# A change to a kernel

A Trainium2 kernel in raw Bass. Each change is traced through the code before it is run; then its result is given, and at the end why.

## The inputs

From the reference program:

~~~python
kernel_name = 'mk_audio_tower_d1_tok_audfeat512_r4_9bf9b0'
~~~

The reference program's inputs, by name, type and shape:

~~~text
x: float32 [32, 256, 64]
L0_tok_kernel: float32 [9, 64, 128]
L0_tok_bias: float32 [128]
L0_attn_in_proj_w: float32 [128, 644]
L0_attn_conv_w: float32 [384, 1, 4]
L0_attn_conv_b: float32 [384]
L0_attn_dt_bias: float32 [4]
L0_attn_A_log: float32 [4]
L0_attn_D_skip: float32 [4]
L0_attn_norm_w: float32 [256]
L0_attn_out_proj_w: float32 [256, 128]
L0_ffn_ln_in_g: float32 [128]
L0_ffn_ln_in_b: float32 [128]
L0_ffn_router_w: float32 [128, 16]
L0_ffn_router_b: float32 [16]
L0_ffn_ew1: float32 [16, 128, 512]
L0_ffn_eb1: float32 [16, 512]
L0_ffn_ew2: float32 [16, 512, 128]
L0_ffn_eb2: float32 [16, 128]
L0_ffn_sw1: float32 [128, 256]
L0_ffn_sb1: float32 [256]
L0_ffn_sw2: float32 [256, 128]
L0_ffn_sb2: float32 [128]
L0_ffn_ff_ln_g: float32 [128]
L0_ffn_ff_ln_b: float32 [128]
L0_ffn_ff_w1: float32 [128, 512]
L0_ffn_ff_b1: float32 [512]
L0_ffn_ff_w2: float32 [512, 128]
L0_ffn_ff_b2: float32 [128]
~~~

## The kernel

This version passes the check below. Parts that the changes do not touch are left out, as marked.

~~~python
import concourse.bass as bass
from concourse import mybir
from collections import namedtuple
from contextlib import ExitStack
Unit = namedtuple("Unit", "u n q")
def rounds(eng, first, last, turn, stops):
    at = first
    for r in sorted(stops) + [last]:
        if r > at:
            with eng.Fori(at, r) as i:
                turn(i)
        if r in stops:
# ... lines 13 to 53 left out
def later(eng, counter, value):
    if not isinstance(value, int) or value > 0:
        eng.wait_ge(counter, value)
def audio_tower(nc, x2, tok_kernel, tok_bias, in_proj, conv_w, conv_b, dt_bias, A_log, D_skip, norm_w,
# ... lines 58 to 70 left out
    UNITS = SEQS // 2
    NCH = 2 * SEQS
    UT = 2 * L
    NH, HD, NS = 4, 64, 64
# ... lines 75 to 107 left out
    with ctx:
# ... lines 109 to 126 left out
        a_neg = sb("a_neg", [CH, 4, NH])
# ... lines 128 to 255 left out
        uu = take(CH, 16)
# ... lines 257 to 261 left out
        tt = take(CH, 16)
# ... lines 263 to 265 left out
        dA = nab
# ... lines 267 to 349 left out
        psum = ctx.enter_context(nc.psum_tensor("psum", [128, 8, 512], fp32))
        chain_count = {}
        def link(eng, counter, ins):
            chain_count[counter.name] = chain_count.get(counter.name, 0) + 1
            ins.then_inc(counter, 1)
            eng.wait_ge(counter, chain_count[counter.name])
# ... lines 356 to 362 left out
        zeros_ready = sem("zeros_ready")
        pool_turns = sem("pool_turns")
        bands_ready = sem("bands_ready")
        squares_ready = sem("squares_ready")
        row_squares_ready = sem("row_squares_ready")
        windows_ready = sem("windows_ready")
        wsq_ready = sem("wsq_ready")
        ident_ready = sem("ident_ready")
        consts_ready = sem("consts_ready")
        states_ready = sem("states_ready")
        warm = sem("warm")
        scale_ready = sem("scale_ready")
        splits_ready = sem("splits_ready")
        wnorm_ready = sem("wnorm_ready")
        folded = sem("folded")
        tokw_padded = sem("tokw_padded")
        hi_ready = sem("hi_ready")
        splits = [(tokw, [v[:, :, :] for v in tokw2]), (w_in, [v[:, :] for v in w_in2]), (w_tap, [v[:, :, :] for v in w_tap2])]
        def part_of(n):
            return slice(n * NCH // XPARTS, (n + 1) * NCH // XPARTS)
        def parts_at(t):
            return [t + 1] if t + 1 < XPARTS else []
        def rows(v, parts):
# ... lines 386 to 394 stand in the diff
                 "diff_ready gate_ready late_load first_load tails_filled counted table_ready")
        s = {n: sem("a_" + n) for n in names.split()}
# ... lines 397 to 402 stand in the diff
        def at(t, lag):
            return t - lag if 0 <= t - lag < UNITS else None
        def routed(t):
            return ROUTE_AT.index(t) if t in ROUTE_AT else None
        def chosen(t):
            return [m for m in range(len(GROUPS) - 1) if t == GROUPS[m][-1] + 3]
        def routed_before(t):
            return len([m for m in ROUTE_AT if m < t])
        def group_of(u):
            return [u in g for g in GROUPS].index(True)
        def rows_of(u):
            return slice(4 * F * u, 4 * F * (u + 1))
        XROW, EOFF, FOFF = 0, 256, 512
        names = "xT_psum hT_ready w1_ready up_psum eh_ready down_psum yo_ready"
        X = namedtuple("X", names)(*[sem("x_" + n) for n in names.split()])
        x_here = [sem(f"x_here{q}") for q in range(8)]
        y_stored = [sem(f"y_stored{q}") for q in range(8)]
        names = ("y0 y1 mixed ve_ready rs_ready fh_ready fhT_psum fh_hi fhT_ready "
                 "up_psum up_used down_psum rest_ready out_ready st0 st1 w_parts bias_parts")
        D = namedtuple("D", names)(*[sem("d_" + n) for n in names.split()])
        y_here = (D.y0, D.y1)
        stored = (D.st0, D.st1)
        with nc.Block() as block:
            x2t = x2.rearrange("(n p) c -> p n c", p=128)
            @block.sync
            def _(sp):
# ... lines 429 to 443 left out
                for dst, src in ((cb[:, :], conv_b),
                                 (cw_bc[:, :], conv_w[256 * KC:384 * KC].rearrange("(p k) -> p k", k=KC)),
                                 (dtb[:, :], rows(dt_bias, CH)), (a_log[:, :], rows(A_log, CH)),
                                 (d_col[0:64, :], rows(D_skip[0:4:2], 64)),
                                 (d_col[64:128, :], rows(D_skip[1:4:2], 64)), (nw[:, :], norm_w),
                                 (w_out, out_proj.rearrange("(c p) f -> p c f", p=128))):
                    with nc.allow_non_contiguous_dma(reason="small vectors"):
                        sp.dma_start(dst, src).then_inc(ld_ssm, 16)
                load(1)
                for n in range(1, XPARTS):
                    all_tokens(n)
                for dst, src in ((lng[:, :], ln_g), (lnb[:, :], ln_b), (rw[:, :], router_w),
                                 (rb[:, :], rows(router_b, CH)), (w_s1[:, :], sw1), (b_s1[:, :], sb1),
                                 (w_s2[:, :, :], sw2.rearrange("(c p) f -> p c f", p=128)),
                                 (b_s2[:, :], rows(sb2, CH)), (fg[:, :], ffg),
                                 (fbb[:, :], ffb), (w_f1[:, :], fw1), (b_f1[:, :], fb1),
                                 (w_f2[:, :, :], fw2.rearrange("(c p) f -> p c f", p=128)),
                                 (b_f2[:, :], rows(fb2, CH)), (b_e1[:, :], eb1)):
                    with nc.allow_non_contiguous_dma(reason="small vectors"):
                        sp.dma_start(dst, src).then_inc(ld_ffn, 16)
                sp.wait_ge(zeros_ready, 1)
                for n in range(SPARE):
# ... lines 466 to 482 stand in the diff
                                         rows(dec_rows_of[b % 2, n].rearrange("r t -> (r t)"), p1 - p0)
                                         .rearrange("p o t -> p (o t)"))\
                                .then_inc(db_here[n], 16)
                for t in range(UNITS + 1):
                    if t + 2 < UNITS: load(t + 2)
                    if t >= 1: decays_out(t - 1); decays_in(t - 1)
                w1v = w1.rearrange("p (e h) -> p e h", e=E)
                def first_layers(e0, e1, loaded):
                    sp.dma_start(w1v[:, e0:e1, 0:DH], ew1[e0:e1].rearrange("e d h -> d e h")).then_inc(loaded, 16)
                    sp.dma_start(w1v[:, e0:e1, DH + NF:EW], rows(eb2[e0:e1].rearrange("e f -> (e f)"), 128)
                                 .rearrange("p o (e f) -> p (o e) f", f=F)).then_inc(loaded, 16)
                sp.wait_ge(S.ip_ready, 4 * UNITS)
                sp.wait_ge(S.pd_ready, UNITS)
                sp.dma_start(w2.rearrange("p (n d) -> p n d", d=F),
                             ew2.rearrange("e h d -> (e h) d").rearrange("(n p) d -> p n d", p=128))\
                    .then_inc(S.late_load, 16)
                sp.wait_ge(S.pr_ready, UNITS - 1)
                first_layers(LATE, E, S.late_load)
                sp.wait_ge(S.pr_ready, UNITS)
                first_layers(LAST_FREE, LATE, S.late_load)
                sp.wait_ge(S.po_used, UNITS)
                first_layers(0, LAST_FREE, S.first_load)
# ... lines 505 to 560 left out
                for t in range(UNITS + 4):
                    if t + 2 < UNITS: results_in(t + 2)
                    if t >= 4: store(t - 4)
                for q in range(2):
                    sp.wait_ge(stored[q], 32 * (UNITS // 2))
            @block.tensor
            def _(pe):
                def product(o, stationary, moving, start, stop):
                    nc.tensor.matmul(o, stationary[0], moving[0], start=start, stop=False)
                    nc.tensor.matmul(o, stationary[0], moving[1], start=False, stop=False)
                    return nc.tensor.matmul(o, stationary[1], moving[0], start=False, stop=stop)
                def x_transposes(a):
                    if a == 0:
                        pe.wait_ge(ident_ready, 1)
                    pe.wait_ge(x_in[a % 2], 16 * (a // 2 + 1))
                    later(pe, S.hnT_ready, a)
                    for j in range(4):
                        last = nc.tensor.transpose(psum[:, 0, j * 128:(j + 1) * 128], xin[a % 2][:, j, :],
                                                   ident[:, :])
                    last.then_inc(S.xT_psum, 1)
                def windows(n):
                    pe.wait_ge(row_squares_ready, n + 1)
                    if n == 0:
# ... lines 584 to 589 stand in the diff
                    for c in range(2):
                        for j in range(2):
                            last = nc.tensor.matmul(home[:, c * k:(c + 1) * k],
                                                    band[:, 2 * j + c, :], sqv[:, j, :],
                                                    start=(j == 0), stop=(j == 1))
                    last.then_inc(windows_ready, 1)
                def conv(a, b):
                    pe.wait_ge(S.xT_ready, a + 1)
                    if a == 0:
                        pe.wait_ge(splits_ready, 1)
                    if b is not None:
                        pe.wait_ge(S.dtu_ready, b + 1)
                    for k in range(5):
                        if a == 0 and k == 3:
                            windows(0)
                        last = product(psum[:, 1, 0:UT], [v[:, k, :] for v in tokw2],
                                       [v[:, :, 2 * k:2 * k + L] for v in xT2], k == 0, k == 4)
                    last.then_inc(S.convT_psum, 1)
                def conv_rows(a):
                    pe.wait_ge(S.cT_ready, a + 1)
                    for j in range(4):
                        last = nc.tensor.transpose(psum[0:CH, 1, j * F:(j + 1) * F], cT[:, j * CH:(j + 1) * CH],
                                                   ident[:, :])
# ... lines 613 to 622 left out
                def dt_projection(b, t):
# ... lines 624 to 626 left out
                    later(pe, S.dect_copied, b)
# ... lines 628 to 633 left out
                def bc_projection(b):
                    later(pe, S.ip_used, 4 * b)
                    product(psum[:, 3, 0:UT], [v[:, 512:640] for v in w_in2],
                            [v[:, :, PADL:] for v in hnT2[b % 2]], True, True).then_inc(S.bc_psum, 1)
                def projection(b, k, d):
                    what, part, bank = chunks[k]
                    if k == 0:
                        later(pe, S.ip_used, 4 * b - 2)
                        if d is not None:
                            later(pe, S.up_used, 2 * d - 1)
                    if k == 1:
                        pe.wait_ge(S.ip_used, 4 * b + 1)
                    if k == 2:
                        pe.wait_ge(S.bc_used, b + 1)
                    if k == 3:
                        pe.wait_ge(S.ip_used, 4 * b + 3)
                        if d is not None:
                            pe.wait_ge(S.up_used, 2 * d + 2)
                    o = psum[:, bank, 0:UT]
                    if what == "z":
                        last = product(o, [v[:, part * 128:(part + 1) * 128] for v in w_in2],
                                       [v[:, :, PADL:] for v in hnT2[b % 2]], True, True)
                    else:
                        for w in range(KC):
                            last = product(o, [v[:, w, part * 128:(part + 1) * 128] for v in w_tap2],
                                           [v[:, :, w:w + L] for v in hnT2[b % 2]], w == 0, w == KC - 1)
                    last.then_inc(S.ip_ready, 1)
                def x_rows(b):
                    pe.wait_ge(S.ip_used, 4 * b + 2)
                    later(pe, S.xd_ready, b)
                    for j in range(4):
                        for k in range(2):
                            col = j * DI + k * 128
                            last = nc.tensor.transpose(psum[0:CH, 5 + col // 512,
                                                            col % 512:col % 512 + 128],
                                                       XT[b % 2][:, k, j * CH:(j + 1) * CH], ident[:, :])
                    last.then_inc(S.px_ready, 1)
                def scores(c, n):
# ... lines 672 to 676 left out
                    pe.wait_ge(S.bct_ready, c + 1)
# ... lines 678 to 680 left out
                    nc.tensor.matmul(psum[0:CH, 4, L:L + CH], BT[c % 2][:, t0 + CH:t0 + L],
                                     CT[c % 2][:, t0 + CH:t0 + L], start=True, stop=True)\
                        .then_inc(S.g_ready, 1)
                def dec_rows(b, a):
                    pe.wait_ge(S.dec_ready, b + 1)
                    if a is not None:
                        pe.wait_ge(S.tanh_done, a + 1)
                    nc.tensor.transpose(psum[0:16, 1, 0:CH], dec[b % 2].rearrange("p j h -> p (j h)"),
                                        ident[0:CH, 0:CH]).then_inc(S.dect_psum, 1)
                def mix(c, n):
                    w = 2 * c + n
                    pe.wait_ge(S.m_ready, w + 1)
                    pe.wait_ge(S.xd_ready, c + 1)
                    if w == 0:
                        pe.wait_ge(wsq_ready, 1)
                    if n == 0:
                        later(pe, S.po_used, c)
# ... lines 698 to 755 left out
                def shared_down(d, a, b):
# ... lines 757 to 766 left out
                    if b is not None:
                        pe.wait_ge(S.dect_copied, b + 1)
# ... lines 769 to 799 left out
                        last = nc.tensor.transpose(psum[0:1, 1, k * 128:(k + 1) * 128], entry[:, k:k + 1], ident[:, :])
                    last.then_inc(S.entry_psum, 1)
                for t in range(STEPS):
                    a, b, c, d = at(t, 0), at(t, 1), at(t, 2), at(t, 3)
                    m = routed(t)
                    if b == 0:
                        pe.wait_ge(splits_ready, 3)
                        pe.wait_ge(consts_ready, 1)
                    if 0 < t <= XPARTS - 1:
                        pe.wait_ge(wsq_ready, t + 1)
                    if b is not None: dt_projection(b, t); bc_projection(b)
                    if c is not None: scores(c, 0)
                    if a is not None: x_transposes(a)
                    if b is not None: projection(b, 0, d)
                    if a is not None: conv(a, b)
                    if c is not None: mix(c, 0)
                    if a is not None: conv_rows(a)
                    if c is not None: scores(c, 1)
                    if d is not None: hh_transposes(d, a, t)
                    if b is not None: projection(b, 1, None)
                    if m is not None: ranks(m, d)
                    if t == COUNT_AT:
                        pe.wait_ge(S.hhT_ready, d + 1)
# ... lines 823 to 829 stand in the diff
                    if d is not None: shared_up(d, b)
                    if d == UNITS - 1: ranks(len(GROUPS) - 1, d)
                    if c is not None: mix(c, 1)
                    if b is not None: projection(b, 3, d)
                    if d is not None: shared_down(d, a, b)
                    for n in parts_at(t): windows(n)
                    if a is not None: hn_transposes(a, d, t)
                    if c is not None: output(c)
                    if c is not None: row_sums(c)
                def expert_block(a, b, c):
                    if b:
                        pe.wait_ge(X.w1_ready, b.u + 1)
                        pe.wait_ge(X.hT_ready, b.u + 1)
                        later(pe, X.eh_ready, b.u - 1)
                        for k in range(NF):
                            last = nc.tensor.matmul(psum[:, 2 + b.q % 2, k * 128:(k + 1) * 128],
                                                    w1_blk[b.q % 4][:, k * 128:(k + 1) * 128], hT[b.q % 2],
                                                    start=True, stop=True)
                        last.then_inc(X.up_psum, 1)
                    if c:
                        at = pe.value_load(TABLE[0:1, ds(c.u + FOFF, 1)], min_val=0, max_val=(E - 1) * DH)
                    if a:
                        pe.wait_ge(x_here[a.q], 16 * (a.n + 1))
# ... lines 853 to 870 left out
                pe.wait_ge(S.po_used, UNITS)
# ... lines 872 to 909 left out
            def _(act):
# ... lines 911 to 953 left out
                def silu(b, k):
                    act.wait_ge(S.ip_ready, 4 * b + k + 1)
                    if k == 0:
                        later(act, S.yg_ready, 2 * (b - 1))
                        later(act, S.pr_ready, b - 1)
                    what, part, bank = chunks[k]
                    i = psum[:, bank, 0:UT]
                    if what == "z":
                        nc.scalar.activation(Z[b % 2][:, part, :], i, ACT.Silu).then_inc(S.ip_used, 1)
                    else:
                        nc.scalar.activation(XT[b % 2][:, part, :], i, ACT.Silu, bias=cb[:, part:part + 1])\
                            .then_inc(S.ip_used, 1)
                def bc_begin(b):
                    act.wait_ge(S.bc_psum, b + 1)
                    later(act, S.bct_ready, b)
                    nc.scalar.activation(bc_sum.rearrange("p b t -> p (b t)"), psum[:, 3, 0:UT], ACT.Identity,
                                         scale=cw_bc[:, KC - 1:KC], bias=cb[:, 2:3]).then_inc(S.bc_begun, 1)
                def bc_silu(b):
                    act.wait_ge(S.bc_used, b + 1)
                    i = bc_sum.rearrange("p b t -> p (b t)")
                    nc.scalar.activation(BT[b % 2], i[0:64, :], ACT.Silu)
                    nc.scalar.activation(CT[b % 2], i[64:128, :], ACT.Silu).then_inc(S.bct_ready, 1)
                def square(c, n):
                    act.wait_ge(S.yg_ready, 2 * c + n + 1)
                    nc.scalar.activation(XT[c % 2][:, :, n * L:(n + 1) * L], Yg[:, :, n * L:(n + 1) * L],
                                         ACT.Square).then_inc(S.sq_ready, 1)
                def hhT_copy(d):
                    if d == 0:
                        act.wait_ge(ld_ffn, 16 * 15)
                    act.wait_ge(S.hhT_psum, d + 1)
                    nc.scalar.activation(hhT, psum[:, 0, 0:UT], ACT.Identity, scale=lng[:, 0:1],
                                         bias=lnb[:, 0:1]).then_inc(S.hhT_ready, 1)
                def stage(d):
                    act.wait_ge(S.xst_ready, d + 1)
                    if d < NXS:
                        act.wait_ge(S.st_zeroed, d + 1)
                    nc.scalar.activation(x_st[d % NXS][0:CH, :, :, F].bitcast(i32).rearrange("p j k -> p (j k)"),
                                         row_ids[:, 8 * d:8 * d + 8], ACT.Copy)
                    nc.scalar.activation(x_st[d % NXS][0:CH, :, 1, 0:F], x_st[d % NXS][0:CH, :, 0, 0:F],
# ... lines 993 to 999 stand in the diff
                def shared_silu(d):
                    later(act, S.down_psum, d)
                    for k in range(2):
                        act.wait_ge(S.up_psum, 2 * d + k + 1)
                        nc.scalar.activation(SH[:, k, :], psum[:, 2 + k, 0:UT], ACT.Silu,
                                             bias=b_s1[:, k:k + 1]).then_inc(S.up_used, 1)
                def residual_input(d):
                    act.wait_ge(S.rs8_ready, d + 1)
                    for j in range(4):
                        h = Hb[:, 4 * F * d + j * F:4 * F * d + (j + 1) * F]
                        nc.scalar.activation(h, h, ACT.Identity, scale=r1p[:, 4 * d + j:4 * d + j + 1],
                                             bias=nmr[:, 4 * d + j:4 * d + j + 1])
                def squares(n):
                    act.wait_ge(ld_x[n], 16)
                    nc.scalar.activation(x_sq[:, part_of(n), :], x_all[:, part_of(n), :], ACT.Square)\
                        .then_inc(squares_ready, 1)
                def high_part(n):
                    full, (hi, lo) = splits[n]
                    nc.scalar.activation(hi, full, ACT.Copy).then_inc(hi_ready, 1)
                act.wait_ge(warm, 1)
                nc.scalar.activation(warm_out[:, :], warm_in[:, :], ACT.Silu)
                for t in range(STEPS):
                    a, b, c, d = at(t, 0), at(t, 1), at(t, 2), at(t, 3)
                    if t == 0:
                        act.wait_ge(tokw_padded, 1)
                        act.wait_ge(ld_tok, 32)
                        high_part(0)
                    if b == 0:
                        act.wait_ge(ld_ssm, 16 * 8)
                    if d == 0:
                        act.wait_ge(consts_ready, 1)
                    if b is not None: bc_begin(b)
                    if a is not None: x_copy(a)
                    if t == 0:
                        squares(0)
                        act.wait_ge(ld_proj, 32)
                        high_part(1)
                        act.wait_ge(folded, 1)
                        high_part(2)
                    if b is not None: silu(b, 0)
                    if a is not None: convT_copy(a)
# ... lines 1041 to 1053 stand in the diff
                    if a is not None: hnT_copy(a)
                    if b is not None: silu(b, 3)
                    if d is not None: residual_input(d)
                def act_up(t):
                    act.wait_ge(X.up_psum, t.u + 1)
                    later(act, X.down_psum, t.u - 1)
                    for k in range(NF):
                        last = nc.scalar.activation(EHT[t.q % 2][:, k * 128:(k + 1) * 128],
                                                    psum[:, 2 + t.q % 2, k * 128:(k + 1) * 128],
                                                    ACT.Silu, bias=w1_blk[t.q % 4][:, DH + k:DH + k + 1])
                    last.then_inc(X.eh_ready, 1)
                def gates():
                    act.wait_ge(S.diff_ready, 1)
                    nc.scalar.activation(LG[:, :], LG[:, :], ACT.Exp, scale=1.0 / TEMP)
                    nc.scalar.activation(e2, gsum, ACT.Exp, scale=1.0 / TEMP).then_inc(S.gate_ready, 1)
                streamed(act, act_up, NBLK, 8)
                gates()
                nc.scalar.activation(warm_out[:, :], warm_in[:, :], ACT.Silu)
                def fh_norm(u):
                    act.wait_ge(D.rs_ready, u + 1)
                    later(act, D.fhT_psum, u)
                    for j in range(4):
                        last = nc.scalar.activation(fh[:, j, :], mo[u % 2][:, j, :], ACT.Identity,
# ... lines 1077 to 1096 left out
            def _(pool):
                nc.gpsimd.memset(ident[:, :], 0.0)
                nc.gpsimd.memset(half[:, :], 0.5)
                link(pool, S.pool_link, nc.gpsimd.memset(band, 1.0))
# ... lines 1101 to 1108 left out
                link(pool, S.pool_link, last)
# ... lines 1110 to 1126 left out
                nc.gpsimd.memset(tri[:, :], 0.0)
                link(pool, S.pool_link, nc.gpsimd.iota(iota_i, pattern=[[-1, E]], base=E, channel_multiplier=0))
                nc.gpsimd.tensor_copy(rev_iota[:, :], iota_i)
                link(pool, S.pool_link, nc.gpsimd.iota(iota_r, pattern=[[CAP, E]], base=0, channel_multiplier=0))
                nc.gpsimd.tensor_copy(region[:, :], iota_r)
                link(pool, S.pool_link, nc.gpsimd.iota(iota_b, pattern=[[128, 1]], base=0,
                                                     channel_multiplier=1))
                nc.gpsimd.tensor_copy(block_no[:, :], iota_b)
                nc.gpsimd.iota(row_ids[:, :], pattern=[[1, 2 * NCH]], base=0, channel_multiplier=2 * NCH)
                nc.gpsimd.affine_select(out=diag8, in_=diag8, compare_op=ALU.not_equal, fill=1.0, base=0,
                                        pattern=[[0, 8], [-1, CH]], channel_multiplier=1)
                nc.gpsimd.affine_select(out=tri[:, :], in_=tri[:, :], compare_op=ALU.is_ge, fill=1.0,
                                        base=0, pattern=[[-1, CH]], channel_multiplier=1).then_inc(consts_ready, 1)
                pool.wait_ge(consts_ready, 1)
                def wnorm_of(n):
                    pool.wait_ge(wsq_ready, n + 1)
                    nc.gpsimd.tensor_tensor(wnorm[:, part_of(n)], wsq[:, part_of(n)],
                                            half[0:CH, :].to_broadcast([CH, NCH // XPARTS]), ALU.pow)\
                        .then_inc(wnorm_ready, 1)
                wnorm_of(0)
                pool.wait_ge(ld_ssm, 16 * 8)
                link(pool, S.pool_link, nc.gpsimd.tensor_tensor(a_neg[:, 0, :], euler[0:CH, 0:NH], a_log[:, :],
                                                              ALU.pow))
# ... lines 1150 to 1156 stand in the diff
                    pool.wait_ge(S.tanh_done, a + 1)
                    later(pool, S.h_ready, a)
                    nc.gpsimd.tensor_tensor(v_b.rearrange("p (j f) -> p j f", f=F),
                                            v_t.rearrange("p (j f) -> p j f", f=F),
                                            tokb[:, :].unsqueeze(1).broadcast_to([CH, 4, F]),
                                            ALU.add).then_inc(S.biased, 1)
                def exp_of(b):
                    pool.wait_ge(S.nab_ready, b + 1)
                    nc.gpsimd.tensor_tensor(ee, euler[0:CH, :], nab, ALU.pow).then_inc(S.exp_ready, 1)
                def rstd_of(a):
                    pool.wait_ge(S.stats_ready, a + 1)
                    later(pool, S.hn_ready, a)
                    nc.gpsimd.tensor_scalar(neg[:, :], mv[:, :, 0], -1.0, 0.0, ALU.mult, ALU.add)
                    link(pool, S.pool_link, nc.gpsimd.tensor_tensor(ve, mv[:, :, 1], eps_row[0:CH, 0:4], ALU.add))
                    link(pool, S.pool_link, nc.gpsimd.tensor_tensor(rstd, ve, minus_half[0:CH, 0:4], ALU.pow))
                    nc.gpsimd.tensor_tensor(nmn[:, :], neg[:, :], rstd, ALU.mult).then_inc(S.rstd_ready, 1)
# ... lines 1173 to 1180 stand in the diff
                    pool.wait_ge(S.t_ready, 2 * c + n + 1)
                    if n == 0:
                        pool.wait_ge(S.ip_used, 4 * c + 4)
                    nc.gpsimd.tensor_tensor(Yg[:, :, n * L:(n + 1) * L], Yg[:, :, n * L:(n + 1) * L],
                                            Z[c % 2][:, :, n * L:(n + 1) * L], ALU.mult)\
                        .then_inc(S.yg_ready, 1)
                def rr_of(c):
                    pool.wait_ge(S.ms_ready, c + 1)
                    nc.gpsimd.tensor_tensor(rr, ms, minus_half[0:CH, 0:4], ALU.pow).then_inc(S.rr_ready, 1)
                def rs8_of(c):
                    pool.wait_ge(S.ve8_ready, c + 1)
                    later(pool, S.xst_ready, c)
                    g = slice(4 * c, 4 * c + 4)
                    nc.gpsimd.tensor_scalar(neg8[:, :], MV[:, g, 0], -1.0, 0.0, ALU.mult, ALU.add)
                    link(pool, S.pool_link, nc.gpsimd.tensor_tensor(rs8[:, :], ve8[:, :], minus_half[0:CH, 0:8],
                                                                    ALU.pow))
                    nc.gpsimd.tensor_tensor(nm2[:, :], neg8[:, :], rs8[:, 4:8], ALU.mult)
# ... lines 1198 to 1204 stand in the diff
                        pool.sem_inc(pool_turns)
# ... lines 1206 to 1212 stand in the diff
                                    ap=idx[g % 3][:, col:col + 1], axis=0),
                                in_=x_st[u % NXS][:, j, k, :], in_offset=None,
                                bounds_check=last_slot, oob_is_err=False).then_inc(scattered[u % NXS], 16)
                for t in range(STEPS):
# ... lines 1217 to 1228 stand in the diff
                    if c == UNITS - 1: scatter(UNITS - 4, (2,))
                    if early: scatter(u, (1,))
                    if a is not None: exp_of(a)
                    if c is not None: rs8_of(c)
                    for n in parts_at(t): wnorm_of(n)
                    if u == UNITS - 5: scatter(u, range(4))
                scatter(UNITS - 4, (3,))
                for u in range(UNITS - 3, UNITS - 1):
                    scatter(u, range(4))
                last_row = pool.to_reg(CH * 2 * NCH - 1)
                def rows_out(t):
                    pool.wait_ge(X.yo_ready, t.u + 1)
                    pool.sem_inc(pool_turns)
                    nc.gpsimd.indirect_dma_start(
                        out=y_tokens, out_offset=bass.IndirectOffsetOnAxis(ap=xb[t.q][:, F:F + 1].bitcast(i32), axis=0),
                        in_=YO[t.q], in_offset=None, bounds_check=last_row, oob_is_err=False)\
                        .then_inc(y_stored[t.q], 16)
                streamed(pool, rows_out, NBLK, 8, {c: lambda c=c: scatter(UNITS - 1, (c,)) for c in range(4)})
                def rstd_last(u):
                    pool.wait_ge(D.ve_ready, u + 1)
                    later(pool, D.fh_ready, u)
                    link(pool, S.pool_link, nc.gpsimd.tensor_tensor(rs3[:, :], ve3[:, :], minus_half[0:CH, 0:4],
                                                                   ALU.pow))
                    nc.gpsimd.tensor_tensor(nm3[:, :], neg3[:, :], rs3[:, :], ALU.mult).then_inc(D.rs_ready, 1)
                def rest_of(u):
                    pool.wait_ge(D.mixed, u + 1)
                    later(pool, D.out_ready, u - 3)
                    link(pool, S.pool_link, nc.gpsimd.tensor_tensor(rest2, Hb[:, rows_of(u)],
# ... lines 1257 to 1265 left out
            def _(dve):
                V = nc.vector
                def own(ins):
                    link(dve, S.dve_link, ins)
# ... lines 1270 to 1286 left out
                    for j in range(4):
                        last = V.bn_aggr(mv[:, j, :], st[:, j, :])
                    last.then_inc(S.stats_ready, 1)
                def dt_first(b):
                    dve.wait_ge(S.pd_ready, b + 1)
                    ins = V.tensor_tensor(uu.rearrange("p (j h) -> p j h", h=NH),
                                          psum[0:CH, 1, :].rearrange("p (j n) -> p j n", n=128)
                                          [:, :, 124:128],
                                          dtb[:, :].unsqueeze(1).broadcast_to([CH, 4, NH]), ALU.add)
                    ins.then_inc(S.dtu_ready, 1)
                    dve.wait_ge(S.dtu_ready, b + 1)
                    later(dve, S.exp_ready, b)
                    later(dve, S.dec_ready, b)
                    V.scalar_tensor_tensor(nab, uu, -1.0, uu, ALU.mult, ALU.min)\
                        .then_inc(S.nab_ready, 1)
                def dt_rest(b):
                    dve.wait_ge(S.exp_ready, b + 1)
                    own(V.tensor_scalar(qq, ee, 2.0, None, ALU.add))
                    own(V.reciprocal(rq, qq))
                    own(V.scalar_tensor_tensor(ss, ee, 2.0, rq, ALU.mult, ALU.mult))
                    over_k = ss.unsqueeze(2).broadcast_to([CH, 16, NK - 1])
                    own(V.tensor_tensor(factor[:, :, 1:NK], over_k, over_k, ALU.mult))
                    own(V.tensor_tensor_scan(series.rearrange("p n k -> p (n k)"),
# ... lines 1310 to 1316 stand in the diff
                    u = psum[:, 3, 0:UT].rearrange("p (b t) -> p b t", b=2)
                    for back in range(1, KC):
                        o = bc_sum[:, :, back:]
                        last = V.scalar_tensor_tensor(o, u[:, :, 0:L - back], cw_bc[:, KC - 1 - back:KC - back], o,
                                                      ALU.mult, ALU.add)
                        if back < KC - 1:
                            own(last)
                    last.then_inc(S.bc_used, 1)
                def x_scale(b):
                    dve.wait_ge(S.px_ready, b + 1)
                    dve.wait_ge(S.dt_ready, b + 1)
                    later(dve, S.y_psum, 2 * b)
                    V.tensor_tensor(Xd.rearrange("p j (h d) -> p (j h) d", d=HD),
                                    psum[0:CH, 5:7, :].rearrange("p k (g d) -> p (k g) d", d=HD),
                                    dt[b % 2].unsqueeze(2).broadcast_to([CH, 4 * NH, HD]),
                                    ALU.mult).then_inc(S.xd_ready, 1)
                def scans(c, n):
                    dve.wait_ge(db_here[n], 32 * (c + 1))
                    o = DB[n][:, 0:8, :].rearrange("p r t -> p (r t)")
                    V.tensor_tensor_scan(o, o, diag8.rearrange("p r t -> p (r t)"), 0.0, ALU.mult, ALU.add)\
                        .then_inc(S.scan_done, 1)
                def decayed_scores(c, n):
                    w = 2 * c + n
                    dve.wait_ge(S.scan_done, w + 1)
                    dve.wait_ge(S.g_ready, w + 1)
# ... lines 1342 to 1349 left out
                def cum_decays(b):
                    dve.wait_ge(S.dect_copied, b + 1)
                    v = dec_st[b % 2][:, 1, :]
                    V.tensor_tensor_scan(v, v, ones_col[64:80, :].to_broadcast([16, CH]), 1.0, ALU.mult, ALU.mult)\
                        .then_inc(S.cum_ready, 1)
# ... lines 1355 to 1373 left out
                def residual(c):
# ... lines 1375 to 1380 left out
                    last.then_inc(S.po_used, 1)
                def new_stats(c):
                    dve.wait_ge(S.po_used, c + 1)
# ... lines 1384 to 1528 left out
                link(dve, S.dve_link, V.memset(wait_carrier[:, :], 0.0))
# ... lines 1530 to 1556 left out
                for t in range(STEPS):
# ... lines 1558 to 1575 left out
                    if t == COUNT_AT:
                        dve.wait_ge(S.bct_ready, UNITS)
# ... lines 1578 to 1646 left out
                def last(ins):
                    link(dve, S.dve_link, ins)
                def mixture(u):
# ... lines 1650 to 1653 left out
                    for j in range(4):
                        ins = V.scalar_tensor_tensor(g[:, j, :], GY[u % 2][:, 2 * j, :],
# ... lines 1656 to 1658 left out
                    for j in range(4):
                        ins = V.scalar_tensor_tensor(g[:, j, :], GY[u % 2][:, 2 * j + 1, :],
# ... lines 1661 to 1720 left out
~~~

## The check

Each version is built for the chip and then run in the instruction-level simulator with its race detector on. The run must end, and the outputs must be finite and agree with the reference within bounds. A version can fail by a data race, a semaphore race, a deadlock, NaN or inf, wrong values, a read of memory that it has not written, or a refusal by the build. The simulator fills memory that was never written with NaN and refuses most reads of bytes that still belong to an earlier tile.

## Change 1, to the kernel above

~~~diff
--- before.py
+++ after.py
@@ -386,9 +386,9 @@
             return v.rearrange("(a n) -> a n", a=1).partition_broadcast(parts) if len(v.shape) == 1 else v
         names = ("x_in0 x_in1 xT_psum hn_hi_ready xT_ready x_hi_ready convT_psum cT_ready conv_done tanh_done biased h_ready "
                  "stats_ready rstd_ready hn_ready hnT_psum hnT_ready pd_ready dtu_ready ip_ready ip_used "
-                 "bc_psum bc_begun bc_used bct_ready nab_ready exp_ready dt_ready dec_ready px_ready xd_ready g_ready dect_psum dect_copied cum_ready dec_stored db_here0 db_here1 scan_done "
+                 "bc_psum bc_begun bc_used bct_ready nab_ready exp_ready dt_ready dec_ready px_ready xd_ready g_ready dect_psum dect_copied cum_ready dec_stored0 dec_stored1 db_here0 db_here1 scan_done "
                  "m_ready y_psum t_ready yg_ready sq_ready sq_summed po_ready pr_ready ms_ready rr_ready "
-                 "po_used dve_link pool_link "
+                 "po_used dve_link pool_link a_ready "
                  "spare_filled st_zeroed ve8_ready rs8_ready xst_ready hhT_psum hhT_ready lg_psum "
                  "lg_ready up_psum up_used ffn_scaled down_psum moe_ready staged mask_ready ranks_psum "
                  "slots_ready idx_ready seen_ready total_psum tail_ready entry_ready entry_psum "
@@ -397,6 +397,7 @@
         S = namedtuple("S", s)(**s)
         x_in = (S.x_in0, S.x_in1)
         db_here = (S.db_here0, S.db_here1)
+        dec_stored = (S.dec_stored0, S.dec_stored1)
         scattered = [sem(f"scattered{q}") for q in range(NXS)]
         chunks = (("x", 0, 2), ("x", 1, 2), ("z", 0, 3), ("z", 1, 3))
         STEPS = UNITS + 6
@@ -466,17 +467,19 @@
                     sp.dma_start(x_slots[E * CAP + n * BLK:E * CAP + (n + 1) * BLK, :], zero_src[:, :])\
                         .then_inc(S.spare_filled, 16)
                 def decays_out(b):
-                    sp.wait_ge(S.cum_ready, b + 1)
+                    sp.wait_ge(S.dect_copied, b + 1)
                     for n in range(2):
                         later(sp, db_here[n], 32 * (b - 1))
                     for n in range(2):
                         sp.dma_start(dec_rows_of[b % 2, n, 0:8, :], dec_st[b % 2][8 * n:8 * n + 8, 0, :])\
-                            .then_inc(S.dec_stored, 16)
+                            .then_inc(dec_stored[n], 16)
+                    sp.wait_ge(S.cum_ready, b + 1)
+                    for n in range(2):
                         sp.dma_start(dec_rows_of[b % 2, n, 8:12, :], dec_st[b % 2][8 * n + 4:8 * n + 8, 1, :])\
-                            .then_inc(S.dec_stored, 16)
+                            .then_inc(dec_stored[n], 16)
                 def decays_in(b):
-                    sp.wait_ge(S.dec_stored, 64 * (b + 1))
                     for n in range(2):
+                        sp.wait_ge(dec_stored[n], 32 * (b + 1))
                         later(sp, S.m_ready, 2 * (b - 1) + n + 1)
                         for p0, p1 in ((0, 112), (112, CH)):
                             sp.dma_start(DB[n][p0:p1, :, :].rearrange("p r t -> p (r t)"),
@@ -584,6 +587,7 @@
                         pe.wait_ge(bands_ready, 1)
                     else:
                         pe.wait_ge(S.tanh_done, n)
+                        later(pe, S.dect_copied, n - 1)
                     k = SEQS // XPARTS
                     home = psum[0:CH, 7 if n == 0 else 1, :]
                     sqv = sq.rearrange("p (b j) -> p j b", j=2)[:, :, n * k:(n + 1) * k]
@@ -823,7 +827,7 @@
                         pe.wait_ge(S.lg_ready, d)
                         counts(FULL_GROUPS)
                     if d is not None: logits(d)
-                    if b is not None: dec_rows(b, a); projection(b, 2, None); x_rows(b)
+                    if b is not None: projection(b, 2, None); x_rows(b); dec_rows(b, a)
                     if t == COUNT_AT + 1:
                         pe.wait_ge(S.moe_ready, d)
                         entries(1)
@@ -993,7 +997,8 @@
                                          ACT.Copy).then_inc(S.staged, 1)
                 def dec_copy(b):
                     act.wait_ge(S.dect_psum, b + 1)
-                    later(act, S.dec_stored, 64 * (b - 1))
+                    later(act, dec_stored[0], 32 * (b - 1))
+                    later(act, dec_stored[1], 32 * (b - 1))
                     nc.scalar.activation(dec_st[b % 2][:, 1, :], psum[0:16, 1, 0:CH], ACT.Copy)
                     nc.scalar.activation(dec_st[b % 2][:, 0, 1:], psum[0:16, 1, 1:CH], ACT.Copy)\
                         .then_inc(S.dect_copied, 1)
@@ -1041,13 +1046,12 @@
                     if d is not None: normed(d)
                     if a is not None: tanh(a)
                     for n in parts_at(t): squares(n)
-                    if d is not None: hhT_copy(d); stage(d)
-                    if b is not None: bc_silu(b)
+                    if d is not None: hhT_copy(d)
                     if a is not None: relu(a)
+                    if b is not None: silu(b, 1); bc_silu(b); silu(b, 2)
+                    if d is not None: stage(d)
                     if b is not None: dec_copy(b)
-                    if b is not None: silu(b, 1)
                     if c is not None: square(c, 0)
-                    if b is not None: silu(b, 2)
                     if d is not None: shared_silu(d)
                     if a is not None: norm(a)
                     if c is not None: square(c, 1)
@@ -1150,7 +1154,7 @@
                 for j in range(3, -1, -1):
                     last = nc.gpsimd.tensor_scalar(a_neg[:, j, :], a_neg[:, 0, :], -1.0, 0.0,
                                                    ALU.mult, ALU.add)
-                link(pool, S.pool_link, last)
+                last.then_inc(S.a_ready, 1)
                 pool.wait_ge(ld_bias, 16)
                 last_slot = pool.to_reg(SLOTS - 1)
                 def add_bias(a):
@@ -1173,8 +1177,6 @@
                 def decay_of(b):
                     pool.wait_ge(S.dt_ready, b + 1)
                     later(pool, S.dect_psum, b - 1)
-                    link(pool, S.pool_link, nc.gpsimd.tensor_tensor(
-                        dA, dt[b % 2], a_neg[:, :, :].rearrange("p j h -> p (j h)"), ALU.mult))
                     nc.gpsimd.tensor_tensor(dec[b % 2].rearrange("p j h -> p (j h)"), euler[0:CH, :], dA, ALU.pow)\
                         .then_inc(S.dec_ready, 1)
                 def gate(c, n):
@@ -1198,7 +1200,7 @@
                     nc.gpsimd.tensor_tensor(nmr[:, g], neg8[:, :], rs8[:, 0:4], ALU.mult)
                     nc.gpsimd.tensor_scalar(r1p[:, g], rs8[:, 0:4], 1.0, 1.0, ALU.mult, ALU.add)\
                         .then_inc(S.rs8_ready, 1)
-                def scatter(u, js):
+                def scatter(u, js, ks=(0, 1)):
                     g = group_of(u)
                     if js[0] == 0:
                         pool.wait_ge(S.idx_ready, g + 1)
@@ -1206,7 +1208,7 @@
                         pool.wait_ge(S.staged, u + 1)
                         pool.sem_inc(pool_turns)
                     for j in js:
-                        for k in range(2):
+                        for k in ks:
                             col = 8 * (u - GROUPS[g][0]) + 2 * j + k
                             nc.gpsimd.indirect_dma_start(
                                 out=x_slots, out_offset=bass.IndirectOffsetOnAxis(
@@ -1217,12 +1219,13 @@
                     a, b, c, u, v = at(t, 0), at(t, 1), at(t, 2), at(t, 5), at(t, 6)
                     early = u is not None and u < UNITS - 5
                     if v is not None and v < UNITS - 5: scatter(v, (2,))
+                    if a is not None: add_bias(a)
                     if b is not None: decay_of(b)
-                    if a is not None: add_bias(a)
                     if c is not None: gate(c, 0)
-                    if v is not None and v < UNITS - 5: scatter(v, (3,))
                     if a is not None: rstd_of(a)
+                    if v is not None and v < UNITS - 5: scatter(v, (3,), (0,))
                     if c is not None: gate(c, 1)
+                    if v is not None and v < UNITS - 5: scatter(v, (3,), (1,))
                     if c == UNITS - 1: scatter(UNITS - 4, (0, 1))
                     if early: scatter(u, (0,))
                     if c is not None: rr_of(c)
@@ -1310,7 +1313,10 @@
                                              factor.rearrange("p n k -> p (n k)"),
                                              coef.rearrange("p n k -> p (n k)"), 0.0, ALU.mult, ALU.add))
                     own(V.tensor_tensor(tt, series[:, :, NK - 1], ss, ALU.mult))
-                    V.scalar_tensor_tensor(dt[b % 2], uu, 0.0, tt, ALU.max, ALU.add)\
+                    own(V.scalar_tensor_tensor(dt[b % 2], uu, 0.0, tt, ALU.max, ALU.add))
+                    if b == 0:
+                        dve.wait_ge(S.a_ready, 1)
+                    V.tensor_tensor(dA, dt[b % 2], a_neg[:, :, :].rearrange("p j h -> p (j h)"), ALU.mult)\
                         .then_inc(S.dt_ready, 1)
                 def bc_taps(b):
                     dve.wait_ge(S.bc_begun, b + 1)
~~~

### Trace

1. The hunks in order.
   - Names: `dec_stored` becomes `dec_stored0/1`, and `a_ready` is added.
   - A tuple `dec_stored` is made.
   - `decays_out`/`decays_in`: row-0 stores go after `dect_copied`, row-1 stores after `cum_ready`, counts are per n.
   - `windows`: adds a wait on `dect_copied` ≥ n-1 (bank 1).
   - PE loop: `dec_rows` moves behind `projection(b, 2)` and `x_rows(b)`.
   - `dec_copy`: waits on both new counters.
   - ACT loop: `silu(b,1)`, `bc_silu`, `silu(b,2)` move ahead of `stage` and `dec_copy`; `relu` moves ahead of `bc_silu`.
   - Pool: `a_neg` signals `a_ready`; `decay_of` loses the dA product; `scatter` gains `ks`; loop order changes.
   - DVE: `dt_rest` computes dA, which aliases `nab`, and then raises `dt_ready`.

2. Stores. `dect_copied` is incremented by the second ACT copy, which writes `dec_st[b%2][:, 0, 1:]`. The first copy writes `[:, 1, :]`. The row-0 stores read `[8n:8n+8, 0, :]`, including column 0, which no printed line writes; it is presumably an initial constant in omitted lines, and its order with the store previously ran through `cum_ready`, a DVE increment. Could a DVE memset of column 0 now be unordered with the sync DMA? The writer is left out. If DVE or Pool wrote it at start, is there still a chain? For DVE: `dect_copied` follows `dect_psum`, which follows `dec_ready` (Pool), which follows `dt_ready` (DVE, later on the DVE queue). DVE's own dve_link waits cover early completions. A Pool writer comes before `consts_ready`, itself ahead of `decay_of`. Either chain reaches sync.

3. The row-1 stores read `[8n+4:8n+8, 1, :]` after `cum_ready` ≥ b+1, and `cum_decays` scans in place on `[:,1,:]` after `dect_copied`. Row 0 is disjoint from that. Correct.

4. Counters. Per n and per b there are two DMAs of 16, hence 32 per b. `decays_in` waits for 32(b+1). Can increments of b+1 meet the wait for b? `decays_out(b+1)` is issued on the same queue after `decays_in(b)` has passed both waits. No. `dec_copy(b)` waits 32(b-1), so for b=2 it wants 32, meaning the stores of unit 0 are complete; slot b%2 is safe. By then unit 1 stores may be in flight on the same counter: were they issued before unit 0's stores finished? `decays_out(1)` comes after `decays_in(0)`, which waited for 32. So the count 32 is a clean step.

5. DRAM reuse. `decays_out(b)` waits `db_here[n]` ≥ 32(b-1), with two DMAs of 16 per b. For b=2, 32 says unit 0's loads have landed. Unit 1's loads could be in flight with unit 0's: does `decays_in(1)` wait for unit 0's? It waits `m_ready` ≥ 2·0+n+1, which follows `scan_done`, itself after `db_here` ≥ 32. Clean.

6. PSUM bank 1, in PE order within a step t: conv(a), conv_rows(a), logits and hidden parts, projection(b,2), x_rows(b), dec_rows(b,a), ..., projection(b,3), shared_down, windows, hn_transposes. `dec_rows(b,a)` waits `tanh_done` ≥ a+1, so bank 1 is past tanh. x_rows uses banks 5 and 6. `windows(n)`, n=t+1, waits `tanh_done` ≥ n = a+1 and now `dect_copied` ≥ n-1 = t = b+1. Thus unit b's copy of bank 1 has ended before windows writes. For n=1, t=0: the value is 0, no wait, and there has been no dec_rows. Good. At t=1, n=2: `dect_copied` ≥ 1, b=0. Good.

7. Who else uses bank 1 after dec_rows? `dt_projection(b+1)` has `later(pe, S.dect_copied, b)`, giving b+1 for the next unit. Its `shared_down` waits `dect_copied` ≥ b+1. Entry transposes also write bank 1 at `psum[0:1, 1, ...]`; their position is `entries(1)` in step COUNT_AT+1, right after the moved `dec_rows` group. Both old and new orders place dec_rows ahead of it. Previously projection(b,2) and x_rows stood between dec_rows and the entry transposes. Is b not None at that step? COUNT_AT waits `bct_ready` ≥ UNITS, so all b are done or current at COUNT_AT. At COUNT_AT b is at most UNITS-1, so with a `bct_ready` wait for UNITS on DVE either that is the last b step or beyond. At COUNT_AT+1, b is None if COUNT_AT = UNITS. The counts at COUNT_AT happen before dec_rows and their banks are hidden. This remains open, with the constant left out.

8. ACT deadlock check. New order at step t: bc_begin(b), x_copy, silu(b,0), convT_copy, ..., tanh(a), hhT_copy(d), relu(a), silu(b,1), bc_silu, silu(b,2), stage(d), dec_copy(b), square(c,0), shared_silu(d). `silu(b,1)` needs `ip_ready` ≥ 4b+2, i.e. projection(b,1). PE issues that after hh_transposes(d), before logits. projection(b,1) waits `ip_used` ≥ 4b+1, silu(b,0), done. `silu(b,2)` needs projection(b,2), which waits `bc_used` ≥ b+1 (DVE bc_taps, needing `bc_begun`), and PE must first pass logits(d) and ranks. logits waits `hhT_ready` (already issued by ACT) or `lg_ready` from DVE.

9. Does any of that PE or DVE work before projection(b,2) need `stage(d)` or `dec_copy(b)`, now later on ACT? `staged` is awaited by Pool's scatter(u) for u=t-5 and older, from earlier steps; at the final scatters also earlier. `dect_copied(b)` is awaited by cum_decays, shared_down, windows, `dt_projection(b+1)` and sync's `decays_out(b)`, all after projection(b,2). DVE's `cum_decays(b)` position is left out, but it must precede nothing that projection(b,2) needs: projection(b,2) needs `bc_used`, and x_rows needs `ip_used` ≥ 4b+2 and `xd_ready` ≥ b. If bc_taps came after cum_decays on DVE, the old order would have had dec_copy before silu(b,2) while the new one closes a cycle: silu(b,2)→projection(b,2)→bc_used→cum_decays→dect_copied→dec_copy. However `bc_silu(b)` already waited `bc_used` before dec_copy in the old ACT order, so bc_taps comes before cum_decays. Closed.

10. x_rows(b) waits `ip_used` ≥ 4b+2: satisfied by silu(b,1), in front of dec_copy. It waits `xd_ready` ≥ b, the previous unit's. dec_rows waits `dec_ready`(b), from Pool, after `dt_ready`. x_scale(b) on DVE needs `px_ready` from x_rows, now ahead of dec_rows: earlier. If x_scale sits after cum_decays or before, both are served. Relu before bc_silu: relu waits for DVE/Pool products of a (omitted); previously bc_silu went first. Could the `h_ready`-side DVE work wait on `bct_ready`? The printed `later(pe, S.dect_copied...)` shows none. scores(c) uses unit c's.

11. ACT ↔ Pool. relu(a) presumably waits `biased`; Pool now runs add_bias(a) first, awaiting `tanh_done` ≥ a+1, which ACT raises before relu. decay_of(b) waits `dt_ready`(b); does tanh(a) depend on decay_of(b)? tanh needs conv_rows(a) on PE; conv(a,b) needs `dtu_ready`, from dt_first. conv_rows precedes dec_rows. No cycle. `add_bias` has `later(S.h_ready, a)`, previous unit.

12. `ip_used` increments remain in order 1,2,3,4 on ACT. Bank reuse: chunks 0,1 are bank 2; chunks 2,3 bank 3. projection(b,2) writes bank 3 after `bc_used`; bc_begin's read precedes bc_used. Fine. shared_silu(d) reads banks 2,3 after.

13. DVE dA. `own` waits for dt. `ss`, `tt` are complete. dA = nab: WAR against Pool's exp_of reading nab, covered by `exp_ready` ≥ b+1. WAR against Pool's decay_of(b-1) reading dA, with writing of nab by `dt_first(b)`: `later(dve, S.dec_ready, b)`. Still good. dt_first(b+1) overwrites dA after `dec_ready` ≥ b+1. The shape is [CH,16] on all three; SBUF, legal. The RAW on Pool is through `dt_ready`.

14. `a_neg`. The four `tensor_scalar` writes j=3..0 end with the in-place j=0; `a_ready` is on the last. Do the first three have completed? Pool's queue is in order and each core works on its own partitions, and the old link waited on the last as well. DVE's wait for `a_ready` at b=0 needs Pool to pass `wnorm_of(0)` and `ld_ssm`; wnorm_of(0) needs `wsq_ready` 1, from windows(0), at step 0. dt_rest(0) is at step 1 or later. No cycle. With the link removed, `pool_link` counts come from Python, so they stay consistent: `last.then_inc` no longer counts in chain_count.

15. exp_of(a): Pool calls `exp_of(a)` at step t for b of the next step; nab_ready(a) from dt_first(a), after dec_ready ≥ a — decay_of(a-1)=decay_of(b), issued earlier in step. OK.

16. Scatter. `scatter(v,(3,),(0,))` then `(1,)`: `js[0]==0` guards waits only, and the sum of DMAs is the same. Col = 8(..)+2·3+k. A hidden wait may depend on js; the counts of `scattered` stay 8 per unit.

17. `dt[b%2]` and `dec[b%2]`: decay_of waits `dect_psum` ≥ b-1. Before, dt was read by Pool and its reuse by dt_rest(b+2) ordered; now only DVE reads dt, and the `own` waits in dt_rest(b+2) ahead of its write of dt cover those reads. Dec is read by dec_rows(b-2), covered.

18. Weighing: nothing certain fails. The riskiest new access is windows(n) against dec_copy's read of bank 1, closed by `later(pe, S.dect_copied, n - 1)`; next is dA over nab, closed by `dve.wait_ge(S.exp_ready, b + 1)`. The residual risk lies in the hidden DVE loop order and the writer of `dec_st` column 0. A pass is forecast.

Verdict before the run: it passes the check (chance of passing: 77 in 100).

### Result

The version passed the check. It also gave the right result on a Trainium2 chip.

## Why change 1 passed

A near version failed with a data race:

~~~text
PsumBankConflict: PSUM bank conflict (core 0): PE WRITE(psum) and the earlier Activation READ(psum) both use PSUM bank 1, partitions 0-31, and nothing orders them: the earlier instruction is Activation instruction #34 and engine PE is only synchronized with Activation instructions through #32.
Prior Instruction I-6568 : ACT Activation out=[dt.float32@arena_set+2028033:[[31480, 16], [1, 123]]] in=[dt.float32@psum_set+513:[[4096, 16], [1, 123]], 0, 1, 0] func=ActivationFunctionType.Copy  update:S[a_dect_copied]++1
[cut]
~~~

From that version to this one:

~~~diff
--- before.py
+++ after.py
@@ -588,4 +588,5 @@
                     else:
                         pe.wait_ge(S.tanh_done, n)
+                        later(pe, S.dect_copied, n - 1)
                     k = SEQS // XPARTS
                     home = psum[0:CH, 7 if n == 0 else 1, :]
~~~

The place most easily broken is PSUM bank 1 between `dec_rows` and the next `windows(n)`. `dec_copy(b)` reads `psum[0:16, 1, ...]` on ScalarE, and for n > 0 `windows` writes `psum[0:CH, 1, :]` from TensorE.

In the passing kernel, `dec_copy(b)` stood before `silu(b, 1)` and `silu(b, 2)` on ACT. The waits `pe.wait_ge(S.ip_used, 4 * b + 2)` in `x_rows(b)` and `pe.wait_ge(S.ip_used, 4 * b + 3)` in `projection(b, 3, d)` therefore each covered the copy before `windows` ran. The change moves both `silu` calls ahead of `dec_copy(b)`, so neither wait covers it any longer. The wait `pe.wait_ge(S.dect_copied, b + 1)` in `shared_down` helps only when d exists, from t = 3.

The added `later(pe, S.dect_copied, n - 1)` restores the order. With n = t + 1 and b = t - 1, the value is b + 1; at t = 1 it is 1.

Without that line, the near version reports a PE write against the ACT Copy that updates `a_dect_copied`, the second copy of `dec_copy`. PE was synchronized only through ACT #32, and the read is #34. The PE instruction is not named; `windows` is likely, since the added line cures it.

The deciding rule is in the message and in the Trainium skill's PSUM page: two engines on one bank and quadrant must be ordered. The chip run of this version gave the right result; the near version on a chip is not run.

The trace in hindsight. Step 6 decided it: the new wait reaches b + 1 before `windows` writes bank 1, recounted as 1 at t = 1 and 0 at t = 0. It did not say that the `ip_used` waits in `x_rows(b)` and `projection(b, 3, d)` had given this order before the ACT move, nor that `shared_down` cannot give it before t = 3.

One clause of step 16 is false: `if js[0] == 0:` guards not only waits but also `pool.sem_inc(pool_turns)`. Its conclusion stands, since the split calls have `js[0]` equal to 3 and skip that block.

Step 2 (writer of column 0 of `dec_st`), step 7 (`COUNT_AT`), step 8 (the waits of `logits`), step 11 (the wait of `relu`) and step 17 (other readers of `dt`) rested on left-out lines. The pass settles these doubts for the simulator's check.

To carry over. When a ScalarE PSUM read is moved behind an instruction whose semaphore TensorE awaits, look for every later TensorE write to that bank that relied on that wait, including the early steps where another stage's wait is skipped.
